# A change to a kernel

A Trainium2 kernel in raw Bass. Each change is traced through the code before it is run; then its result is given, and at the end why.

## The kernel

This version passes the check below. Parts that the changes do not touch are left out, as marked.

~~~python
import concourse.bass as bass
from concourse import mybir
F32 = mybir.dt.float32
BF16 = mybir.dt.bfloat16
F32R = mybir.dt.float32r
U32 = mybir.dt.uint32
ALU = mybir.AluOpType
ACT = mybir.ActivationFunctionType
AX = mybir.AxisListType.X
P = 128
C = 256
CT = C // P
NB, T = 4, 256
TOK = NB * T
TT = TOK // P
HALF = 512
NH = TOK // HALF
# ... lines 18 to 23 left out
def half(h):
    return slice(h * HALF, (h + 1) * HALF)
# ... lines 26 to 31 left out
        self.sem, self.n = nc.alloc_semaphore(name), 0
# ... lines 33 to 35 left out
class Signal:
    def __init__(self, sem, base=0):
        self.sem, self.base, self.total = sem, base, base
    def up(self, n=1):
        self.total += n
        return self.sem
    def at(self, n):
        return self.sem, self.base + n
# ... lines 44 to 46 left out
        self.base = (nc.sbuf_base + 63) // 64 * 64
        self.signals, self.spare, self.kept = {}, [], set()
        self.v_steps, self.a_steps = Steps(nc, "vector_steps"), Steps(nc, "scalar_steps")
        self.fences = nc.alloc_semaphore("stage_fence")
        self.pairs = [nc.alloc_psum_tensor(f"bank{i}", [P, 2, 512], F32) for i in range(4)]
        self.banks = [self.pairs[i // 2][:, i % 2, :] for i in range(8)]
        b = self.buf
        self.XT, self.XC = b("residual", [P, CT, TOK]), b("conditioned", [P, CT, TOK])
        self.ident, self.identb = b("ident", [P, P]), b("identb", [P, P], BF16)
# ... lines 56 to 83 left out
    def at(self, base):
        self.base = base
# ... lines 86 to 98 left out
        at = self.d["vec_offsets"][name] + n
# ... lines 100 to 106 left out
def arrive(k, e):
    e.drain().then_inc(k.fences, 1)
def leave(k, e, n):
    e.wait_ge(k.fences, 4 * n)
def mm(e, out, pairs, start=True, stop=True):
    last = None
    for n, (lhs, rhs) in enumerate(pairs):
        last = e.matmul(out, lhs, rhs, start=start and n == 0, stop=stop and n == len(pairs) - 1, skip_group_check=True)
    return last
# ... lines 116 to 118 left out
def wkv_vector(k, e, jobs, finish=1):
    for at, (l, ct) in enumerate(jobs):
# ... lines 121 to 126 left out
        for b in range(NB):
            dec = k.decay[:, l, ct, b:b + 1]
            now, later = slice(b * T, (b + 1) * T), slice(b * T + 1, (b + 1) * T)
            for x, before, behind in ((k.ekv, k.nf, nb), (k.ek, k.df, db)):
                xs = x[:, ct, now]
                e.tensor_tensor_scan(before[:, later], xs[:, 0:T - 1], dec.to_broadcast([P, T - 1]), 0.0, ALU.add, ALU.mult).then_inc(k.v_steps.sem, 1)
                k.v_tick()
                yield
                e.tensor_tensor_scan(behind[:, now][:, ::-1], dec.to_broadcast([P, T]), xs[:, ::-1], 0.0, ALU.mult, ALU.add).then_inc(k.v_steps.sem, 1)
# ... lines 136 to 166 left out
    l, ct = job
# ... lines 168 to 183 left out
    for l, ct in jobs:
# ... lines 185 to 220 left out
    for ct in range(CT):
# ... lines 222 to 241 left out
def start_sync(k, e):
# ... lines 243 to 246 left out
    e.dma_start(k.ident[:, :], d["ident"]).then_inc(k["load_ident"].up(16), 16)
# ... lines 248 to 257 left out
        e.tensor_scalar(k.kvg[:, :, now], k.kv[:, :, now], k.gain[:, b:b + 1], None, ALU.mult).then_inc(k["side_gained"].up(), 1)
# ... lines 259 to 261 left out
    e.tensor_tensor(k.ekv[:, :, half(h)], k.ek[:, :, half(h)], k.kvg[:, :, half(h)], ALU.mult).then_inc(k["side_weighted"].up(), 1)
def first_exponent(k, e, q):
    h, ct = q // 2, q % 2
# ... lines 265 to 267 left out
def first_scans(k, e, q, x, before, behind, done):
    h, ct = q // 2, q % 2
    for i in range(2):
        b, o = 2 * h + i, ct * HALF + i * T
        dec, xs = k.decay[:, 0, ct, b:b + 1], x[:, ct, b * T:(b + 1) * T]
        e.tensor_tensor_scan(before[:, o + 1:o + T], xs[:, 0:T - 1], dec.to_broadcast([P, T - 1]), 0.0, ALU.add, ALU.mult).then_inc(done.up(), 1)
        e.tensor_tensor_scan(behind[:, o:o + T][:, ::-1], dec.to_broadcast([P, T]), xs[:, ::-1], 0.0, ALU.mult, ALU.add).then_inc(done.up(), 1)
# ... lines 275 to 280 left out
    h, ct = q // 2, q % 2
# ... lines 282 to 291 left out
    h, ct = q // 2, q % 2
# ... lines 293 to 375 left out
def first_den_tensor(k, e, q):
    ct = q % 2
# ... lines 378 to 381 left out
    mm(e, k.banks[2 + ct][:, :], [(k.ident[:, :], a[:, half(ct)]) for a in (k.df, k.nb[1], k.euk)]).then_inc(k["first_den"].up(), 1)
def first_num_tensor(k, e, q):
    ct = q % 2
# ... lines 385 to 387 left out
    mm(e, k.banks[4 + ct][:, :], [(k.ident[:, :], a[:, half(ct)]) for a in (k.nf, k.nb[0], k.db[0])]).then_inc(k["first_num"].up(), 1)
# ... lines 389 to 436 left out
def linear_spread_vector(k, e, p):
# ... lines 438 to 442 left out
    e.tensor_tensor(m.ql[i][:, :, :], q, m.lamq[:, p % 2, :].unsqueeze(1).to_broadcast([P, 2, P]), ALU.mult).then_inc(k["l0_queries"].up(), 1)
    for j in range(m.BY_VECTOR):
        e.tensor_scalar(m.bdq[i][:, j, :], m.qs[i][:, :], m.heads[:, j:j + 1], None, ALU.mult).then_inc(k["l0_queries"].up(), 1)
def linear_vector(k, e):
    m, banks = k.linear, k.banks
# ... lines 448 to 475 left out
    for n in range(m.UNITS + 1):
# ... lines 477 to 490 left out
        if n < m.UNITS and n % 2 == 0:
# ... lines 492 to 495 left out
            e.tensor_tensor(m.kt[s % 2][:, :].rearrange("p (h d) -> p h d", d=16), banks[1][:, 0:P].rearrange("p (h d) -> p h d", d=16),
                            m.lamr[:, tile(t, 8)].unsqueeze(2).to_broadcast([P, 8, 16]), ALU.mult).then_inc(k["l0_rows_out"].up(), 1)
# ... lines 498 to 521 left out
    for ct in range(CT):
# ... lines 523 to 548 left out
def linear_query_scalar(k, e, p):
# ... lines 550 to 554 left out
    e.copy(m.qs[i][:, :], k.banks[0][:, :]).then_inc(k["l0_q_out"].up(), 1)
# ... lines 556 to 558 left out
def linear_key_scalar(k, e, p):
# ... lines 560 to 563 left out
    e.copy(m.kb[p % 2][:, :], k.banks[0][:, :]).then_inc(k["l0_k_out"].up(), 1)
def linear_values_scalar(k, e, n):
# ... lines 566 to 568 left out
    e.copy(k.linear.values(n), k.banks[7][:, tile(n % 2)].rearrange("p (h d) -> p h d", d=16)).then_inc(k["l0_values_out"].up(), 1)
def linear_scalar(k, e):
    m, banks = k.linear, k.banks
# ... lines 572 to 628 left out
def linear_tensor(k, e):
    m, banks = k.linear, k.banks
# ... lines 631 to 649 left out
    for n in range(m.UNITS + 1):
# ... lines 651 to 661 left out
        if n < m.UNITS and n % 2 == 0:
# ... lines 663 to 667 left out
            e.transpose(banks[1][:, 0:P], m.kb[i][:, tile(u)], k.ident[:, :]).then_inc(k["l0_rows"].up(), 1)
# ... lines 669 to 678 left out
        if n == 9:
            e.wait_ge(*k["l0_state_out"].at(5))
            e.wait_ge(*k["ternary_part"].at(2))
            mm(e, banks[1][:, HALF - 1:HALF], [(k.ones[:, :], m.partp[:, 0:1])]).then_inc(k["ternary_sum"].up(), 1)
# ... lines 683 to 719 left out
    for ct in range(CT):
# ... lines 721 to 728 left out
def rows_tensor(k, e, src, n, done):
    for tt in range(TT):
        last = e.transpose(k.banks[6 + tt // 4][0:n, tile(tt % 4)], src[:, tt, :], k.ident[:, :])
        if tt % 4 == 3:
            last.then_inc(done.up(), 1)
def rows_vector(k, e, n, dst, done):
    for h in range(NH):
        e.wait_ge(*done.at(h + 1))
        e.tensor_copy(dst[0:n, half(h)], k.banks[6 + h][0:n, :]).then_inc(k.v_steps.sem, 1)
        last = k.v_tick()
    return last
def pick_top(k, e, scores, taken, hot, revi, tmp, n, after):
    def bc(a):
        return a.unsqueeze(2).to_broadcast([P, TT, n])
    mx, src = tmp[:, 0, :, 0], scores
    e.wait_ge(k.v_steps.sem, after)
# ... lines 745 to 758 left out
class Top1:
    E, F = 8, 512
    FT = F // P
    BLOCKS = TOK // P + E - 1
    NG, ND, NX = 3, 4, 3
    PARTS = 0, 2, 8, BLOCKS
    def __init__(self, k):
# ... lines 766 to 770 left out
        low = k.base
# ... lines 772 to 789 left out
        self.s = [b(f"m0_s{i}", [P, HALF]) for i in range(4)]
# ... lines 791 to 800 left out
def top1_ahead_sync(k, e):
# ... lines 802 to 805 left out
    e.dma_start(m.sorted.rearrange("(s p) c -> p s c", p=P), m.zero[:, :].unsqueeze(1).to_broadcast([P, m.BLOCKS, C])).then_inc(k["m0_cleared"].up(16), 16)
# ... lines 807 to 823 left out
def top1_places(k, e):
    m, banks, E = k.top1, k.banks, k.top1.E
# ... lines 826 to 830 left out
    def wide(a):
        return a[:, :].unsqueeze(2).to_broadcast([P, E, TT])
# ... lines 833 to 838 left out
    e.tensor_tensor(m.place[:, :, :], m.cum[:, :, :], m.tot[:, :, :], ALU.subtract)
# ... lines 840 to 846 left out
    e.tensor_tensor(m.begin[:, :], m.ends[:, :], m.tiles[:, :], ALU.subtract).then_inc(st, 1)
# ... lines 848 to 857 left out
    e.tensor_tensor(m.beyond[:, :, :], m.slots().unsqueeze(2).to_broadcast([P, m.BLOCKS, E]),
                    m.ends[:, :].unsqueeze(1).to_broadcast([P, m.BLOCKS, E]), ALU.is_ge).then_inc(st, 1)
# ... lines 860 to 869 left out
def top1_shared_add(k, e, part):
    for h in range(NH):
        e.wait_ge(*k["m0_shared_down"].at(4 * part + 3 + h))
        for c in range(CT):
            o = k.XT[:, c, half(h)]
            e.tensor_tensor(o, o, k.banks[c * NH + h][:, :], ALU.add).then_inc(k["m0_shared_added"].up(), 1)
def top1_vector(k, e):
    m, banks = k.top1, k.banks
# ... lines 878 to 885 left out
    e.drain().then_inc(k["m0_hot"].up(), 1)
# ... lines 887 to 903 left out
    for h in range(NH):
# ... lines 905 to 914 left out
def top1_scalar(k, e):
    m, banks = k.top1, k.banks
# ... lines 917 to 926 left out
    def x_out(s):
# ... lines 928 to 930 left out
        e.copy(flat(m.xs[s % 2][:, :, :]), banks[0][:, 0:C]).then_inc(k["m0_xs"].up(), 1)
    x_out(0)
    for s in range(m.BLOCKS + 2):
# ... lines 934 to 941 left out
        if o >= 0:
# ... lines 943 to 946 left out
            e.copy(m.o[i][:, :], banks[6 + o % 2][:, 0:C]).then_inc(k["m0_out"].up(), 1)
        o = s - 1
        if 0 <= o < m.BLOCKS:
# ... lines 950 to 952 left out
            e.copy(flat(m.ht[o % 2][:, :, :]), banks[1][:, :]).then_inc(k["m0_ht"].up(), 1)
# ... lines 954 to 986 left out
def top1_tensor(k, e):
    m, banks, F = k.top1, k.banks, k.top1.F
    e.wait_ge(*k["load_m0_router"].at(32))
    token_logits_tensor(k, e, 1, m.wr, m.E, banks[0], k["m0_logits"])
    for tt in range(TT):
        for c in range(CT):
            last = e.transpose(banks[1 + tt // 2][:, tt % 2 * C + c * P:tt % 2 * C + (c + 1) * P], k.XC[:, c, tile(tt)], k.ident[:, :])
# ... lines 994 to 996 left out
    for bank, w in ((banks[6], m.before()), (banks[7], k.ones[:, :])):
# ... lines 998 to 1000 left out
    def shared(n, last):
# ... lines 1002 to 1011 left out
        if o >= last - 4:
            e.wait_ge(*k["m0_shared_product"].at(o + 1))
            for c in range(CT):
                done = mm(e, banks[c * NH + o % 2][:, :], [(m.sd[:, o // 2, tile(c)], m.s[o % 4][:, :])], start=o % 4 < 2, stop=o % 4 >= 2)
# ... lines 1016 to 1018 left out
    def turn_x(s):
# ... lines 1020 to 1022 left out
        for c in range(CT):
            last = e.transpose(banks[0][:, tile(c)], m.xst[:, s, tile(c)], k.ident[:, :])
# ... lines 1025 to 1028 left out
    for s in range(m.BLOCKS + 2):
# ... lines 1030 to 1048 left out
        if 0 <= o < m.BLOCKS:
# ... lines 1050 to 1052 left out
            for j in range(m.FT):
                last = e.transpose(banks[1][:, tile(j)], m.h[o % 2][:, tile(j)], k.ident[:, :])
# ... lines 1055 to 1060 left out
    for h in range(NH):
        e.wait_ge(*k[f"m0_fetched{h}"].at(16 * TT // 2))
        for c in range(CT):
            for x in range(4):
                last = e.transpose(banks[4 + 2 * h + c][:, tile(x)], m.back[:, 4 * h + x, tile(c)], k.ident[:, :])
            last.then_inc(k["m0_back"].up(), 1)
class Banded:
    NG, Q = 16, 16
    W = T // Q
    KEYS = 2 * Q + Q + NG
    NW = HALF // Q
    GROUPS = 2 * TT
    NS = 3
    def __init__(self, k):
        k.at(k.factor_at[2])
        b = k.buf
        self.xn = b("b_xn", [P, CT, TOK])
# ... lines 1078 to 1080 left out
        self.msk32, self.hot32 = b("b_msk32", [P, 2, HALF]), b("b_hot32", [P, P])
        k.at(k.backward_at)
        self.o4 = b("b_o4", [P, 4, TOK])
# ... lines 1084 to 1086 left out
        self.msk = b("b_msk", [P, 2, HALF], BF16)
# ... lines 1088 to 1090 left out
        self.vw = b("b_vw", [P, TOK // 32, C])
        low = k.base
        self.rs = b("b_rs", [P, TOK])
# ... lines 1094 to 1097 left out
        self.qs = b("b_qs", [P, HALF])
        self.rows = k.nc.dram_tensor("b_values", [NB, 3 * self.Q + T, C], F32).ap()
# ... lines 1100 to 1105 left out
def banded_sync(k, e):
# ... lines 1107 to 1114 left out
    e.dma_start(m.rows[:, 0:first, :].rearrange("b r c -> r b c"), m.zero[:, :].unsqueeze(1).to_broadcast([first, NB, C])).then_inc(k["store_b_zero"].up(16), 16)
    e.wait_ge(*k["b_vg_out"].at(1))
    for i in range(2):
        e.dma_start(m.vw[64 * i + 48:64 * i + 64, :, :], m.vg[:, :].unsqueeze(1).to_broadcast([m.NG, TOK // 32, C])).then_inc(k["load_b_vg"].up(16), 16)
    e.wait_ge(*k["store_b_zero"].at(16))
    for b in range(NB):
        e.wait_ge(*k["b_values_out"].at(2 * b + 2))
        e.dma_start(m.rows[b, first:first + T, :].rearrange("(t p) c -> p t c", p=P), m.values()[:, 2 * b:2 * b + 2, :]).then_inc(k[f"store_b_v{b}"].up(16), 16)
    for b in range(NB):
        e.wait_ge(*k[f"store_b_v{b}"].at(16))
        for i in range(2):
            for j in range(3):
                at, to = 64 * i + m.Q * j, m.vw[64 * i + m.Q * j:64 * i + m.Q * (j + 1), 8 * b:8 * b + 8, :]
                for t in range(2):
                    rows = m.rows[b, P * t + at:P * t + at + 64, :].rearrange("(w r) c -> r w c", r=m.Q)
                    e.dma_start(to[:, 4 * t:4 * t + 4, :], rows).then_inc(k[f"load_b_v{b}"].up(16), 16)
def banded_blocks(k, e, n, queries, done):
# ... lines 1132 to 1135 left out
    src = queries[:, tile(g)].rearrange("p (w q) -> p w q", q=m.Q).unsqueeze(2).to_broadcast([P, 8, 8, m.Q])
    own = m.heads[:, :].unsqueeze(1).unsqueeze(3).to_broadcast([P, 8, 8, m.Q])
# ... lines 1138 to 1144 left out
def banded_vector(k, e):
    m, banks = k.banded, k.banks
# ... lines 1147 to 1149 left out
    def wide(i, o):
        return m.st[:, i, o % 4, :].unsqueeze(2).to_broadcast([P, 8, m.KEYS])
    for h in range(NH):
        e.wait_ge(*k["b_mean"].at(h + 1))
        mean = m.rs[:, half(h)].unsqueeze(1).to_broadcast([P, CT, HALF])
        e.tensor_tensor(m.xn[:, :, half(h)], k.XC[:, :, half(h)], mean, ALU.subtract).then_inc(k["b_centred"].up(), 1)
# ... lines 1156 to 1159 left out
    for i in range(2):
        e.tensor_copy(m.kw[i][:, :, 3 * m.Q:], banks[3][:, tile(i, m.NG)].unsqueeze(1).to_broadcast([P, m.NW, m.NG])).then_inc(k["b_kg_out"].up(), 1)
# ... lines 1162 to 1164 left out
    for n in range(m.GROUPS + 1):
# ... lines 1166 to 1174 left out
        if n < m.GROUPS:
# ... lines 1176 to 1182 left out
            e.tensor_tensor(s, scores, wide(0, n), ALU.subtract).then_inc(k["b_shifted"].up(), 1)
# ... lines 1184 to 1190 left out
def banded_keys(k, e, n, bank):
# ... lines 1192 to 1199 left out
    for i in range(3):
        e.copy(kw[:, :, 2 - i:, tile(i, m.Q)], src[:, :, 0:m.W - 2 + i, :]).then_inc(k["b_keys"].up(), 1)
def banded_queries(k, e, n, bank):
# ... lines 1203 to 1206 left out
    e.copy(m.qs[:, :], bank[:, :]).then_inc(k["b_queries"].up(), 1)
def banded_scalar(k, e):
    m, banks = k.banded, k.banks
    for h in range(NH):
# ... lines 1211 to 1214 left out
    for h in range(NH):
# ... lines 1216 to 1219 left out
    for tt in range(TT):
        e.wait_ge(*k["b_values"].at(tt + 1))
        e.copy(m.values()[:, tt, :], banks[tt % 3][:, 0:C]).then_inc(k["b_values_out"].up(), 1)
    banded_keys(k, e, 0, banks[5])
    for n in range(m.GROUPS + 3):
        o = n - 2
        if 0 <= o < m.GROUPS:
# ... lines 1227 to 1229 left out
            e.copy(flat(m.pt[o % 2][:, :, :]), banks[2][:, :]).then_inc(k["b_turned_out"].up(), 1)
# ... lines 1231 to 1243 left out
def banded_out(k, e, o):
# ... lines 1245 to 1251 left out
    for i in range(4):
        rows = slice(32 * i, 32 * i + 32)
        dst = m.o4[rows, 2 * hh:2 * hh + 2, h * HALF + g * P:h * HALF + (g + 1) * P].rearrange("p a (w q) -> p w a q", q=m.Q)
        e.copy(dst, mixed[rows, :, 2 * i:2 * i + 2, :]).then_inc(k["b_out"].up(), 1)
def banded_pool(k, e):
# ... lines 1257 to 1265 left out
    for h in range(NH):
# ... lines 1267 to 1272 left out
def banded_tensor(k, e):
    m, banks = k.banded, k.banks
    for h in range(NH):
# ... lines 1276 to 1301 left out
    for n in range(m.GROUPS + 2):
# ... lines 1303 to 1321 left out
        if o >= 0:
# ... lines 1323 to 1325 left out
            for i in range(4):
                last = e.transpose(banks[2][:, tile(i)], flat(m.s[o % m.NS][:, 2 * i:2 * i + 2, :]), k.ident[:, :])
# ... lines 1328 to 1340 left out
        if o >= 0:
# ... lines 1342 to 1351 left out
            for w in range(8):
                i, j = w % 2, w // 2
                rows = slice(64 * i, 64 * i + 64)
                last = e.matmul(out[:, i, tile(j)], m.vw[rows, 16 * h + 4 * g + j, tile(hh)], m.pt[o % 2][rows, j, :], start=True, stop=True, skip_group_check=True)
# ... lines 1356 to 1359 left out
class Lora:
# ... lines 1361 to 1364 left out
    def __init__(self, k):
        k.at(k.high)
        b, E, F, FT = k.buf, self.E, self.F, self.FT
        low = k.base
        k.at(k.ahead)
        self.wr, self.revi = b("r_wr", [P, CT, E]), b("r_revi", [P, TT, E])
        k.at(low)
        self.w1, self.w3, self.w2 = b("r_w1", [P, CT, F]), b("r_w3", [P, CT, F]), b("r_w2", [P, FT, C])
        self.b1, self.b3, self.a2, self.b2 = b("r_b1", [P, CT, F]), b("r_b3", [P, CT, F]), b("r_a2", [P, FT, C]), b("r_b2", [P, CT, C])
# ... lines 1374 to 1380 stand in the diff
        self.st = b("r_st", [P, 4, TT])
        k.at(low)
        after = k.base
        k.at(k.factor_at[2])
        self.maskx = b("r_maskx", [P, 2, CT, HALF])
        k.at(after)
# ... lines 1387 to 1392 stand in the diff
    def order(self):
        out = []
        for ft in range(self.FT + 1):
            if ft < self.FT:
                out.append((ft, 0))
            if ft > 0:
                out.append((ft - 1, 1))
        return out
def lora_ahead_sync(k, e):
    m, d = k.lora, k.d
    e.dma_start(m.wr[:, :, :], d["r_router"]).then_inc(k["load_r_router"].up(16), 16)
# ... lines 1404 to 1412 stand in the diff
    m, banks, E = k.lora, k.banks, k.lora.E
    def bc(a, n=E):
        return a.unsqueeze(2).to_broadcast([P, TT, n])
# ... lines 1416 to 1421 stand in the diff
    e.tensor_reduce(st[:, 0, :], pr, AX, ALU.max).then_inc(k.v_steps.sem, 1)
    settled()
    e.tensor_tensor(pr, pr, bc(st[:, 0, :]), ALU.subtract).then_inc(k["r_shifted"].up(), 1)
    e.wait_ge(*k["r_exp"].at(1))
    e.tensor_reduce(st[:, 0, :], pr, AX, ALU.add).then_inc(k.v_steps.sem, 1)
# ... lines 1427 to 1438 left out
        e.tensor_reduce(st[:, i, :], m.tmp[:, 1, :, 0:8], AX, ALU.add).then_inc(k.v_steps.sem, 1)
        settled()
    e.tensor_tensor(st[:, 2, :], st[:, 0, :], st[:, 1, :], ALU.add).then_inc(k.v_steps.sem, 1)
    settled()
    e.reciprocal(st[:, 2, :], st[:, 2, :]).then_inc(k.v_steps.sem, 1)
# ... lines 1444 to 1452 stand in the diff
        for c in range(CT):
            e.wait_ge(*k["r_spread_out"].at(6 * h + 2 * c + 2))
            if h:
                e.wait_ge(*k["r_down"].at(2))
            e.tensor_tensor(m.md[c][:, :], m.maskx[:, 1, c, :], m.maskx[:, 0, c, :], ALU.subtract).then_inc(k.v_steps.sem, 1)
# ... lines 1458 to 1463 left out
        for x, (ft, i) in enumerate(units):
# ... lines 1465 to 1472 left out
            if x == 0:
                e.wait_ge(*k["r_spread_out"].at(6 * h + 6))
# ... lines 1475 to 1493 left out
            e.wait_ge(*k["r_down"].at(2 * h + c + 1))
            add_residual(k, e, h, c, banks[m.DOWN[h][c]])
def lora_scalar(k, e):
    m, banks = k.lora, k.banks
# ... lines 1498 to 1504 stand in the diff
            e.wait_ge(*k["r_low_sum"].at(2))
        for c in range(CT):
# ... lines 1507 to 1512 stand in the diff
        for x, (ft, i) in enumerate(units):
            n = 14 * h + x
            e.wait_ge(*k["r_up"].at(n + 1))
            before = [y for y in range(x) if units[y][1] == i]
            if before:
                e.wait_ge(*k["r_weighted"].at(14 * h + before[-1] + 1))
            e.activation(m.sl[i][:, :], banks[2 * (ft % 2)][:, :], ACT.Silu).then_inc(k["r_gate"].up(), 1)
            if x:
                step(background, 4)
# ... lines 1522 to 1527 stand in the diff
            e.wait_ge(*k["r_down"].at(2 * h))
        for ft in range(m.FT):
            e.wait_ge(*k["r_weighted"].at(14 * h + max(at[ft, 0], at[ft, 1]) + 1))
            e.tensor_tensor(m.ys[:, ft, :], m.y[0][ft % 3][:, :], m.y[1][ft % 3][:, :], ALU.add).then_inc(k["r_y_sum"].up(), 1)
def lora_tensor(k, e):
# ... lines 1533 to 1539 stand in the diff
        for b, w in zip(m.LOW[h][c], (m.a1, m.a3)):
# ... lines 1541 to 1550 stand in the diff
    def low(h, ft, i):
        e.wait_ge(*k["r_weighted"].at(14 * h + at[ft, i] + 1))
        for c in range(CT):
            last = e.matmul(banks[4 + 2 * i + c][:, :], m.a2[:, ft, tile(c)], m.y[i][ft % 3][:, :], start=ft == 0, stop=ft == FT - 1, skip_group_check=True)
        last.then_inc(k["r_second"].up(), 1)
    def down(h, c):
        bank = banks[m.DOWN[h][c]][:, :]
# ... lines 1558 to 1562 left out
    def body(h):
        for x, (ft, i) in enumerate(units):
            b = 2 * (ft % 2)
            if i == 0:
                if ft >= 2:
                    e.wait_ge(*k["r_product"].at(14 * h + at[ft - 2, 1] + 1))
                if ft >= 2:
                    base(h, ft)
# ... lines 1571 to 1576 left out
                low(h, ft, 0)
                if ft > 0:
                    low(h, ft - 1, 1)
        low(h, FT - 1, 1)
    low_products(0, 0)
# ... lines 1582 to 1597 stand in the diff
    spread_masks(1, 0)
    e.wait_ge(*k["r_low_sum"].at(2))
    spread_masks(1, 1)
    down(0, 0)
    e.wait_ge(*k["r_spread_out"].at(10))
    low_products(1, 0)
    spread_weights(1)
    down(0, 1)
    e.wait_ge(*k["r_spread_out"].at(12))
    base(1, 1)
# ... lines 1608 to 1614 left out
class Grouped:
    D, KV, R = 128, 4, 4
    SC = float(128) ** -0.5
    STEPS = 4 * NH
# ... lines 1619 to 1621 left out
    def __init__(self, k):
# ... lines 1623 to 1625 left out
        self.sq, self.turn = [b(f"g_sq{i}", [P, HALF]) for i in range(2)], [b(f"g_turn{i}", [P, HALF]) for i in range(2)]
        self.rs = b("g_rs", [P, R + 1, HALF])
# ... lines 1628 to 1630 left out
        q, v, self.mean = b("g_q0", [P, R + 1, HALF]), b("g_v0", [P, HALF]), b("g_mean", [P, CT * (R + 1)])
        assert k.lora.first < k.base - 32 and k.base <= k.lora.first + 4 * TOK
        k.at(k.lora.first + 4 * TOK)
        self.wqk = b("g_wqk", [P, CT, (R + 1) * D])
        self.q, self.th = [q, b("g_q1", [P, R + 1, HALF])], [b(f"g_th{i}", [P, R, HALF]) for i in range(2)]
        self.v, self.st = [v, b("g_v1", [P, HALF])], b("g_st", [P, 3, 2 * self.UNITS])
        self.pp = [b(f"g_p{i}", [P, self.W]) for i in range(self.UNITS)]
        self.pt = [b(f"g_pt{i}", [P, HALF]) for i in range(2)]
        self.end = k.base
def both(a):
    return a.rearrange("p (b t) -> p b t", b=2)
def table(a):
    return a.unsqueeze(1).to_broadcast([a.shape[0], 2, T])
def grouped_ahead_sync(k, e):
    m, d = k.grouped, k.d
    e.wait_ge(*k["r_spread"].at(12))
# ... lines 1647 to 1710 left out
def grouped_centre(k, e, g):
# ... lines 1712 to 1718 left out
    e.tensor_tensor(heads, heads, m.mean[:, :].unsqueeze(2).to_broadcast([P, CT * (m.R + 1), D]), ALU.subtract).then_inc(k["g_centred"].up(), 1)
# ... lines 1720 to 1727 left out
def grouped_rotate(k, e, f, j):
# ... lines 1729 to 1743 left out
    e.tensor_tensor(o, o, turn[:, :], ALU.subtract if j < 4 else ALU.add).then_inc(k["g_rotated"].up(), 1)
# ... lines 1745 to 1775 left out
def grouped_add(k, e, l, c):
# ... lines 1777 to 1779 left out
    if l >= m.STEPS - 2 and c == CT - 1:
        e.drain().then_inc(k["residual"].up(), 1)
# ... lines 1782 to 1873 left out
    bank = k.banks[(9 * f + j) % 2]
# ... lines 1875 to 1906 left out
def grouped_turned_out(k, e, a, b, j):
# ... lines 1908 to 1911 left out
    e.copy(m.pt[n % 2][:, :], grouped_turned_bank(k, a, n)[:, :]).then_inc(k["g_turned_out"].up(), 1)
# ... lines 1913 to 2003 left out
    bank = grouped_free(k, e, f, j)
# ... lines 2005 to 2008 left out
    bank = grouped_free(k, e, f, 5 + i)
# ... lines 2010 to 2018 left out
        at = (f % 2) * 4 + x
# ... lines 2020 to 2031 left out
    bank = k.banks[3 + n % 2]
# ... lines 2033 to 2037 left out
def grouped_transpose(k, e, a, b, j):
# ... lines 2039 to 2044 left out
    for hd in range(m.R):
        last = e.transpose(grouped_turned_bank(k, a, n)[:, tile(hd)], m.pp[4 * b + hd][:, tile(j)], k.ident[:, :])
# ... lines 2047 to 2123 left out
class Quantised:
    I = 704
# ... lines 2126 to 2129 left out
    def __init__(self, k):
        b, I, IT, ROWS = k.buf, self.I, self.IT, self.ROWS
# ... lines 2132 to 2135 left out
        low = k.base
# ... lines 2137 to 2172 left out
def quantised_weights(k, e, i):
# ... lines 2174 to 2177 left out
    else:
        src, dst, inv = m.w2f[:, :, :], m.w2t[:, :, :], m.inv[:, 2 * m.I:m.ROWS * P].unsqueeze(1).to_broadcast([P, m.IT, C])
# ... lines 2180 to 2195 left out
def quantised_vector(k, e):
    m, banks, I = k.quantised, k.banks, k.quantised.I
    e.wait_ge(*k["load_q_scales"].at(16))
    for n in range(TT + 7):
        tt = n - 7
        if 0 <= tt < TT:
# ... lines 2202 to 2206 left out
            if tt % 4 == 3:
                e.drain().then_inc(k["residual"].up(), 1)
# ... lines 2209 to 2242 left out
def quantised_scalar(k, e):
    m, banks, I = k.quantised, k.banks, k.quantised.I
    pb = [banks[5][:, :].bitcast(BF16), banks[6][:, :].bitcast(BF16)]
    for n in range(TT + 6):
        tt = n - 5
        if 0 <= tt < TT:
# ... lines 2249 to 2252 left out
            e.copy(flat(m.hqt[i][:, 0:m.IT - 1, :]), pb[1][:, 0:(m.IT - 1) * P]).then_inc(k["q_ht_out"].up(), 1)
            e.copy(m.hqt[i][0:64, m.IT - 1, :], pb[1][0:64, (m.IT - 1) * P:m.IT * P]).then_inc(k["q_ht_out"].up(), 1)
        tt = n - 2
        if 0 <= tt < TT:
# ... lines 2257 to 2260 left out
            e.copy(flat(m.xqt[i][:, :, :]), pb[0][:, 0:C]).then_inc(k["q_xt_out"].up(), 1)
        tt = n
        if 0 <= tt < TT:
# ... lines 2264 to 2266 left out
            e.copy(m.xt[tt % 2][:, :], banks[4][:, 0:C]).then_inc(k["q_rows_out"].up(), 1)
# ... lines 2268 to 2297 left out
    m, banks, I = k.quantised, k.banks, k.quantised.I
# ... lines 2299 to 2352 left out
class Selective:
    EI, N, ET = 512, 16, 4
# ... lines 2355 to 2365 left out
        self.bc3, self.pick3 = b("s_bc3", [6 * N, TOK], BF16), b("s_pick3", [6 * N, 2 * N], BF16)
        self.rs, self.r1 = b("s_rs", [P, TOK]), b("s_r1", [P, TOK])
        self.rest = [b(f"s_rest{i}", [2 * N, HALF]) for i in range(2)]
        self.middle = [b(f"s_middle{i}", [2 * N, HALF], BF16) for i in range(2)]
# ... lines 2370 to 2389 left out
    bank, n = k.banks[4 * h + et][:, :].rearrange("p (b t) -> p b t", b=2), 3 * (4 * h + et)
# ... lines 2391 to 2396 left out
def selective_rows(k, e):
    m, N = k.selective, k.selective.N
    bank, rest, middle = k.banks[4][0:2 * N, :], m.rest[0][:, :], m.middle[0][:, :]
# ... lines 2400 to 2403 left out
    e.tensor_tensor(rest, bank, m.bc3[0:2 * N, half(0)], ALU.subtract).then_inc(k.v_steps.sem, 1)
    e.wait_ge(k.v_steps.sem, k.v_tick())
    e.tensor_copy(middle, rest).then_inc(k.v_steps.sem, 1)
    e.wait_ge(k.v_steps.sem, k.v_tick())
    e.tensor_tensor(rest, rest, middle, ALU.subtract).then_inc(k.v_steps.sem, 1)
# ... lines 2409 to 2425 left out
def selective_vector(k, e):
    m, banks, N, ET = k.selective, k.banks, k.selective.N, k.selective.ET
    for i in range(3):
        e.tensor_copy(m.pick3[2 * N * i:2 * N * (i + 1), :], k.ident[0:2 * N, 0:2 * N]).then_inc(k["s_picks"].up(), 1)
# ... lines 2430 to 2471 left out
    for ct in range(CT):
        selective_add(k, e, 1, ct)
def selective_scalar(k, e):
    m, banks, ET, N = k.selective, k.banks, k.selective.ET, k.selective.N
# ... lines 2476 to 2483 left out
    def low_out(h):
        e.wait_ge(*k["s_low"].at(h + 1))
        e.copy(m.r1[:, half(h)], banks[5 if h else 0][:, :]).then_inc(k["s_low_out"].up(), 1)
# ... lines 2487 to 2498 left out
    def pair_out(p):
        e.wait_ge(*k["s_spread_b"].at(2 * p + 2))
        e.copy(m.rep[:, 2 * p:2 * p + 2, :], k.pairs[3][:, :, :]).then_inc(k["s_rep"].up(2), 2)
    def spread_out(r):
# ... lines 2503 to 2505 left out
        e.copy(m.rep[:, r % 16, :], banks[7][:, :]).then_inc(k["s_rep"].up(), 1)
    def decays(n):
        h, et, np = m.JOBS[n]
# ... lines 2509 to 2548 left out
    e.copy(m.rest[1][:, :], banks[4][0:2 * N, :]).then_inc(k["s_late_rows"].up(), 1)
    pair_out(2)
    for n in range(len(m.JOBS)):
        if n >= 2:
            decays(n)
        if n == 2:
            pair_out(3)
            for et in range(ET):
                e.activation(m.diag[:, et, :], k.ident[:, :], ACT.Copy, scale=k.vcol("s_wd", et)).then_inc(k["s_diag"].up(), 1)
# ... lines 2558 to 2560 left out
        if n == 8:
            e.wait_ge(*k["s_late_rows"].at(1))
            e.copy(m.bc3[0:2 * N, half(1)], m.rest[1][:, :]).then_inc(k["s_late_high"].up(), 1)
        if n == 13:
            e.wait_ge(*k["s_late_rest"].at(1))
            e.copy(m.middle[1][:, :], m.rest[1][:, :]).then_inc(k["s_late_middle"].up(), 1)
            e.copy(m.bc3[2 * N:4 * N, half(1)], m.rest[1][:, :]).then_inc(k["s_late_middle"].up(), 1)
        if n == 22:
            e.wait_ge(*k["s_late_rest"].at(2))
            e.copy(m.bc3[4 * N:6 * N, half(1)], m.rest[1][:, :]).then_inc(k["s_rows_late"].up(), 1)
# ... lines 2571 to 2590 left out
def selective_pool(k, e):
# ... lines 2592 to 2602 left out
    for n, (h, et, np) in enumerate(m.JOBS):
        if n == 10:
            e.wait_ge(*k["s_late_high"].at(1))
            e.tensor_tensor(m.rest[1][:, :], m.rest[1][:, :], m.bc3[0:2 * N, half(1)], ALU.subtract).then_inc(k["s_late_rest"].up(), 1)
        if n == 16:
            e.wait_ge(*k["s_late_middle"].at(2))
            e.tensor_tensor(m.rest[1][:, :], m.rest[1][:, :], m.middle[1][:, :], ALU.subtract).then_inc(k["s_late_rest"].up(), 1)
# ... lines 2610 to 2626 left out
        e.tensor_tensor(m.bu[n % m.NBU][:, :, :], m.rep[:, 2 * np:2 * np + 2, :],
                        m.du[:, et, half(h)].unsqueeze(1).to_broadcast([P, 2, HALF]), ALU.mult).then_inc(k["s_input"].up(), 1)
# ... lines 2629 to 2632 left out
def selective_tensor(k, e):
    m, banks, ET, N = k.selective, k.banks, k.selective.ET, k.selective.N
    def spread_b(r):
# ... lines 2636 to 2640 left out
        mm(e, banks[7][:, :], [(m.pick3[:, x:x + 1].to_broadcast([6 * N, P]), m.bc3[:, half(r // 16)])]).then_inc(k["s_spread_b"].up(), 1)
    def spread_pair(p):
        if p:
            e.wait_ge(*k["s_rep"].at(2 * p))
        for i in range(2):
            x = 2 * p + i
            last = e.matmul(banks[6 + i][:, :], m.pick3[:, x:x + 1].to_broadcast([6 * N, P]), m.bc3[:, half(0)], start=True, stop=True, skip_group_check=True)
        last.then_inc(k["s_spread_b"].up(2), 2)
    def spread_c(n):
        h, et, np = m.JOBS[n]
        for i in range(2):
            x = N + 2 * np + i
            last = e.matmul(banks[4 + i][:, :], m.pick3[:, x:x + 1].to_broadcast([6 * N, P]), m.bc3[:, half(h)], start=True, stop=True, skip_group_check=True)
# ... lines 2654 to 2661 left out
    def rows(h):
# ... lines 2663 to 2674 left out
    for h in range(NH):
# ... lines 2676 to 2685 left out
    rows(0)
# ... lines 2687 to 2690 left out
    rows(1)
# ... lines 2692 to 2694 left out
    for n in range(last + 1):
# ... lines 2696 to 2712 left out
        if n:
# ... lines 2714 to 2719 left out
            for i in range(2):
                summed = e.matmul(banks[6][:, :], k.ident[:, :], m.bu[(n - 1) % m.NBU][:, i, :], start=np == 0 and i == 0,
# ... lines 2722 to 2756 left out
    for ct in range(CT):
        project(1, ct, ET - 1)
class Top4:
    E, I, K = 16, 176, 4
    Q = E * I // P
    SI = 2 * I
    SHARED = 3 * NH
    UNITS = SHARED + Q * NH
    def __init__(self, k):
# ... lines 2766 to 2770 left out
        self.rows, self.rows3 = b("e_rows", [E, TOK]), b("e_rows3", [96, TOK], BF16)
        self.lg = b("e_lg", [P, TT, 2 * E])
        self.pr, self.bi, self.hot, self.tk = [b(n, [P, TT, E]) for n in ("e_pr", "e_bi", "e_hot", "e_tk")]
        self.tmp, self.st, self.middle = b("e_tmp", [P, 2, TT, 16]), b("e_st", [P, TT]), b("e_middle", [E, TOK], BF16)
# ... lines 2775 to 2777 left out
        self.xs = [b(f"e_xs{i}", [P, CT, TOK], F32R) for i in range(2)]
        self.sel, self.selb = [b(f"e_sel{j}", [96, P]) for j in range(4)], [b(f"e_selb{j}", [96, P], BF16) for j in range(2)]
        self.cf = [b(f"e_cf{j}", [P, HALF]) for j in range(4)]
        self.s = [b(f"e_s{i}", [P, HALF]) for i in range(4)]
        self.h = [[b(f"e_h{i}{j}", [P, HALF], F32R) for j in range(2)] for i in range(4)]
    def shared_rows(self, n):
        return min(P, self.SI - (n // NH) * P)
# ... lines 2785 to 2791 left out
def top4_sync(k, e):
    m, d = k.top4, k.d
    for q in range(m.Q):
# ... lines 2795 to 2800 left out
        e.dma_start(m.sel[j][:, :], d["e_sel"][q // 2, q % 2]).then_inc(k[f"load_e_weights{j}"].up(16), 16)
def top4_loaded(k, e, q):
    e.wait_ge(*k[f"load_e_weights{q % 4}"].at(48 * (q // 4 + 1)))
def top4_pick(k, e, q):
# ... lines 2805 to 2808 left out
    e.tensor_copy(m.selb[q % 2][:, :], m.sel[q % 4][:, :]).then_inc(k["e_picked"].up(), 1)
def top4_product(k, e, n):
    m = k.top4
    rows = m.shared_rows(n) if n < m.SHARED else P
    s = m.s[n % 4][0:rows, :]
    e.wait_ge(*k["e_gate"].at(n + 1))
    e.tensor_tensor(s, s, k.banks[5 + 2 * (n % 2)][0:rows, :], ALU.mult).then_inc(k["e_product"].up(), 1)
    return s
def top4_vector(k, e):
    m, banks, E = k.top4, k.banks, k.top4.E
    pr, bi, hot, tk, st = m.pr[:, :, :], m.bi[:, :, :], m.hot[:, :, :], m.tk[:, :, :], m.st
    def bc(a):
        return a.unsqueeze(2).to_broadcast([P, TT, E])
    def rowb(n):
        return m.srow[:, n, :].unsqueeze(1).to_broadcast([P, TT, E])
    def settled():
        e.wait_ge(k.v_steps.sem, k.v_tick())
    for h in range(NH):
        e.wait_ge(*k["e_x_high"].at(h + 1))
        e.tensor_tensor(m.xs[1][:, :, half(h)], k.XC[:, :, half(h)], m.xs[0][:, :, half(h)], ALU.subtract).then_inc(k["e_x_low"].up(), 1)
# ... lines 2829 to 2836 left out
    e.tensor_tensor(pr, pr, bc(st[:, :]), ALU.subtract).then_inc(k["e_shifted"].up(), 1)
# ... lines 2838 to 2855 left out
    r = m.rows[:, :]
    for h in range(NH):
        e.wait_ge(*k["e_rows_turned"].at(h + 1))
        e.tensor_copy(r[:, half(h)], banks[2 + h][0:E, :]).then_inc(k["e_rows_out"].up(), 1)
    e.wait_ge(*k["e_rows_out"].at(NH))
    e.wait_ge(*k["e_zeroed"].at(1))
    e.tensor_copy(m.rows3[0:E, :], r).then_inc(k.v_steps.sem, 1)
    settled()
    e.tensor_tensor(r, r, m.rows3[0:E, :], ALU.subtract).then_inc(k.v_steps.sem, 1)
    settled()
    e.tensor_copy(m.middle[:, :], r).then_inc(k.v_steps.sem, 1)
    settled()
    e.tensor_copy(m.rows3[32:32 + E, :], m.middle[:, :])
    e.tensor_tensor(r, r, m.middle[:, :], ALU.subtract).then_inc(k.v_steps.sem, 1)
    settled()
    e.tensor_copy(m.rows3[64:64 + E, :], r).then_inc(k["e_rows_ready"].up(), 1)
    top4_pick(k, e, 0)
    for n in range(m.K - 1, m.UNITS + 1):
        x = n - 1 - m.SHARED
        if x >= 0:
            hi, lo = m.h[x % 4]
            e.wait_ge(*k["e_hidden_high"].at(x + 1))
            e.tensor_tensor(lo[:, :], m.s[(n - 1) % 4][:, :], hi[:, :], ALU.subtract).then_inc(k["e_hidden_low"].up(), 1)
# ... lines 2879 to 2887 left out
    for h in range(NH):
        e.wait_ge(*k["e_down"].at(m.UNITS - 1 + h))
        for c in range(CT):
            add_residual(k, e, h, c, banks[c * NH + h])
def top4_split(k, e, q):
# ... lines 2893 to 2896 left out
    e.copy(m.wsp[q % 2][0][:, :, :, :], m.wgu[q % 4][:, :, :, :]).then_inc(k["e_weights_high"].up(), 1)
    if q >= 4:
        e.wait_ge(*k["e_down"].at(m.SHARED + 2 * (q - 4) + 2))
    e.copy(m.wdsp[q % 4][0][:, :], m.wd[q % 4][:, :]).then_inc(k["e_weights_high"].up(), 1)
def top4_scalar(k, e):
    m, banks, E = k.top4, k.banks, k.top4.E
    pr = m.pr[:, :, :]
    for h in range(NH):
        conditioned(k, e, 7, h)
        e.copy(m.xs[0][:, :, half(h)], k.XC[:, :, half(h)]).then_inc(k["e_x_high"].up(), 1)
# ... lines 2907 to 2913 left out
    def spread_out(n):
        x = n - m.SHARED
        if 0 <= x < m.UNITS - m.SHARED:
# ... lines 2917 to 2919 left out
            e.copy(m.cf[x % 4][:, :], banks[4 + 2 * (n % 2)][:, :]).then_inc(k["e_spread_out"].up(), 1)
    for n in range(m.UNITS + 1):
        x = n - 1 - m.SHARED
        if x >= 0:
# ... lines 2924 to 2926 left out
            e.copy(m.h[x % 4][0][:, :], m.s[(n - 1) % 4][:, :]).then_inc(k["e_hidden_high"].up(), 1)
        if n < m.UNITS:
            rows = m.shared_rows(n) if n < m.SHARED else P
# ... lines 2930 to 2936 left out
            e.activation(m.s[n % 4][0:rows, :], banks[4 + 2 * (n % 2)][0:rows, :], ACT.Silu).then_inc(k["e_gate"].up(), 1)
# ... lines 2938 to 2940 left out
def top4_pool(k, e):
    m = k.top4
    e.memset(m.rows3[:, :], 0.0).then_inc(k["e_zeroed"].up(), 1)
    for q in range(m.Q):
        e.wait_ge(*k["e_weights_high"].at(2 * q + 1))
        e.tensor_tensor(m.wsp[q % 2][1][:, :, :, :], m.wgu[q % 4][:, :, :, :], m.wsp[q % 2][0][:, :, :, :], ALU.subtract).then_inc(k["e_weights_low"].up(), 1)
        e.wait_ge(*k["e_weights_high"].at(2 * q + 2))
        e.tensor_tensor(m.wdsp[q % 4][1][:, :], m.wd[q % 4][:, :], m.wdsp[q % 4][0][:, :], ALU.subtract).then_inc(k["e_weights_low"].up(), 1)
def top4_tensor(k, e):
    m, banks = k.top4, k.banks
# ... lines 2951 to 2953 left out
    def spread(n):
        x = n - m.SHARED
        if 0 <= x < m.UNITS - m.SHARED:
# ... lines 2957 to 2960 left out
            mm(e, banks[4 + 2 * (n % 2)][:, :], [(m.selb[x // 2 % 2][:, :], m.rows3[:, half(x % 2)])]).then_inc(k["e_spread"].up(), 1)
    for n in range(m.UNITS + 2):
        if n < m.UNITS:
            gate, up, h = banks[4 + 2 * (n % 2)], banks[5 + 2 * (n % 2)], n % 2
            if n < m.SHARED:
                if n >= 2:
                    e.wait_ge(*k["e_product"].at(n - 1))
                f, rows, x = (n // 2) * P, m.shared_rows(n), [k.XC[:, c, half(h)] for c in range(CT)]
                mm(e, gate[0:rows, :], [(m.sg[:, c, f:f + rows], x[c]) for c in range(CT)])
                mm(e, up[0:rows, :], [(m.sg[:, c, m.SI + f:m.SI + f + rows], x[c]) for c in range(CT)]).then_inc(k["e_up"].up(), 1)
# ... lines 2971 to 2981 left out
        if n == 3:
            e.wait_ge(*k["e_coefficients"].at(1))
            for tt in range(TT):
                turned = e.transpose(banks[2 + tt // 4][0:m.E, tile(tt % 4)], m.pr[:, tt, :], k.ident[:, :])
# ... lines 2986 to 2988 left out
            e.wait_ge(*k["e_rows_out"].at(NH))
        for o in (() if n < 3 else (0, 1) if n == 3 else (n - 2,)):
# ... lines 2991 to 2996 left out
            for c in range(CT):
                if o < m.SHARED:
                    rows = m.shared_rows(o)
                    pairs = [(m.sd[0:rows, o // 2, tile(c)], m.s[o % 4][0:rows, :])]
# ... lines 3001 to 3003 left out
                last = mm(e, banks[c * NH + h][:, :], pairs, start=o < 2, stop=o >= m.UNITS - 2)
# ... lines 3005 to 3007 left out
def build_program(nc, d, out):
# ... lines 3009 to 3080 left out
    for h in range(NH):
# ... lines 3082 to 3084 left out
def _constants(np):
    c = {}
    c["ident"] = np.eye(128, dtype=np.float32)
    c["l0_dist"] = (np.arange(128)[:, None] - np.arange(129)[None, :]).astype(np.float32)
    c["l0_steps"] = -np.arange(128, dtype=np.float32)
    for n in (8, 16):
        c[f"revi{n}"] = np.broadcast_to((n - np.arange(n)).astype(np.float32), (128, 8, n)).copy()
    late = np.ones((8, 8), np.float32)
    late[:, 0] = 0.0
    c["m0_const"] = np.concatenate([np.broadcast_to(np.arange(15, dtype=np.float32), (128, 15)), np.arange(128, dtype=np.float32)[:, None],
                                    np.broadcast_to(late.reshape(64), (128, 64)), np.triu(np.ones((128, 128), np.float32), 1)], 1)
    c["sel16"] = np.broadcast_to(np.eye(16, dtype=np.float32)[:, :, None], (16, 16, 128)).copy()
# ... lines 3097 to 3099 left out
    mask = np.where(seen, 0.0, -1e30).astype(np.float32)[:, None, None, :].repeat(2, 1).repeat(8, 2)
    mask[:, 0, 0, 0:32] = -1e30
    mask[:, 0, 2, 0:16] = -1e30
    mask[16:] = 0.0
    c["b_mask"] = mask.reshape(128, 2, 512)
    c["b_hot"] = (j % 16 == i).astype(np.float32)
# ... lines 3106 to 3120 stand in the diff
    c["rope_sin"] = np.concatenate([np.sin(fr), -np.sin(fr)], 0).astype(np.float32)
    es = np.zeros((11, 2, 96, 128), np.float32)
    for f in range(16 * 176):
        for part in range(3):
            es[f // 256, (f // 128) % 2, 32 * part + f // 176, f % 128] = 1.0
    c["e_sel"] = es
    return c
def _layout(inputs, np):
# ... lines 3129 to 3152 left out
    ofs, at = {}, 0
# ... lines 3154 to 3173 left out
    r["r_a1"], r["r_a3"] = km(a["L1_ffn_A1"].reshape(256, 256).T), km(a["L1_ffn_A3"].reshape(256, 256).T)
# ... lines 3175 to 3186 left out
    r["q_rows1"] = km(np.concatenate([w1, np.zeros((128, 256), np.float32)], 0))
    r["q_rows2"] = km(w2)
    r["q_w1"] = km(w1.T)
    r["q_w2"] = km(np.concatenate([w2.T, np.zeros((64, 256), np.float32)], 0))
# ... lines 3191 to 3203 left out
    r["e_shared_down"] = km(np.concatenate([sd, np.zeros((32, 256), np.float32)], 0))
# ... lines 3205 to 3220 left out
~~~

## The check

Each version is built for the chip and then run in the instruction-level simulator with its race detector on. The run must end, and the outputs must be finite and agree with the reference within bounds. A version can fail by a data race, a semaphore race, a deadlock, NaN or inf, wrong values, a read of memory that it has not written, or a refusal by the build. The simulator fills memory that was never written with NaN and refuses most reads of bytes that still belong to an earlier tile.

## Change 1, to the kernel above

~~~diff
--- before.py
+++ after.py
@@ -1374,7 +1374,8 @@
         self.first = k.base
         self.rows = b("r_rows", [18, TOK])
         self.a1, self.a3 = b("r_a1", [P, CT, C]), b("r_a3", [P, CT, C])
-        self.sel, self.selx = b("r_sel", [18, 2, P]), b("r_selx", [18, 2, CT, P])
+        self.selx = b("r_selx", [18, 2, CT, P], BF16)
+        self.rows3, self.pick3 = b("r_rows3", [96, TOK], BF16), b("r_pick3", [96, 32], BF16)
         low = k.base
         self.pr = b("r_pr", [P, TT, E])
         self.hot, self.tmp = b("r_hot", [P, TT, 18]), b("r_tmp", [P, 2, TT, 16])
@@ -1387,6 +1388,10 @@
         self.rwb = b("r_rwb", [P, 2, HALF])
         self.am = [[b(f"r_am{i}{j}", [P, CT, HALF]) for j in range(2)] for i in range(2)]
         self.ys = b("r_ys", [P, FT, HALF])
+        after = k.base
+        k.at(after - 4 * HALF)
+        self.middle = b("r_middle", [18, TOK], BF16)
+        k.at(after)
         self.y = [[b(f"r_y{i}{j}", [P, HALF]) for j in range(3)] for i in range(2)]
         self.sl = [b(f"r_sl{i}", [P, HALF]) for i in range(2)]
         self.md, self.u2, self.u3 = self.sl, self.am[0][0], [self.am[0][1][:, c, :] for c in range(CT)]
@@ -1404,9 +1409,8 @@
     e.dma_start(m.revi[:, :, :], d["revi8"]).then_inc(k["load_r_router"].up(16), 16)
 def lora_sync(k, e):
     m, d = k.lora, k.d
-    for a, name in ((m.a1, "r_a1"), (m.a3, "r_a3"), (m.sel, "r_sel")):
+    for a, name in ((m.a1, "r_a1"), (m.a3, "r_a3")):
         e.dma_start(a[:, :, :], d[name]).then_inc(k["load_r_first"].up(16), 16)
-    e.dma_start(m.selx[:, :, :, :], d["r_selx"]).then_inc(k["load_r_first"].up(16), 16)
     for a, name in ((m.w1, "r_w1"), (m.w3, "r_w3"), (m.b1, "r_b1"), (m.b3, "r_b3"), (m.a2, "r_a2"), (m.b2, "r_b2"), (m.w2, "r_w2")):
         e.dma_start(a[:, :, :], d[name]).then_inc(k["load_r"].up(16), 16)
 def lora_vector(k, e):
@@ -1416,6 +1420,10 @@
     def settled():
         e.wait_ge(k.v_steps.sem, k.v_tick())
     pr, st, hot = m.pr[:, :, :], m.st, m.hot
+    for i in range(3):
+        e.tensor_copy(m.pick3[32 * i:32 * (i + 1), :], k.ident[0:32, 0:32]).then_inc(k["r_tables"].up(), 1)
+    e.tensor_copy(m.selx[:, :, :, :].rearrange("r i c (q p) -> r (i c q) p", p=32),
+                  k.ident[0:18, 0:16].unsqueeze(2).to_broadcast([18, 16, 32])).then_inc(k["r_tables"].up(), 1)
     e.wait_ge(*k["r_logits"].at(1))
     e.tensor_copy(flat(pr), banks[6][:, 0:TT * E]).then_inc(k.v_steps.sem, 1)
     settled()
@@ -1444,9 +1452,10 @@
     settled()
     for i in range(2):
         e.tensor_tensor(hot[:, :, 16 + i], st[:, i, :], st[:, 2, :], ALU.mult).then_inc(k["r_hot"].up(), 1)
-    n = rows_vector(k, e, 18, m.rows, k["r_rows_turned"])
-    e.wait_ge(k.v_steps.sem, n)
-    e.drain().then_inc(k["r_rows_ready"].up(), 1)
+    e.wait_ge(*k["r_zeroed"].at(1))
+    for h in range(NH):
+        e.wait_ge(*k["r_rows_turned"].at(h + 1))
+        e.tensor_copy(m.rows3[0:18, half(h)], banks[6 + h][0:18, :]).then_inc(k["r_rows_high"].up(), 1)
     units = m.order()
     for h in range(NH):
         background = wkv_vector(k, e, [(4 + h, 0), (4 + h, 1)])
@@ -1498,7 +1507,9 @@
     e.wait_ge(*k["r_shifted"].at(1))
     e.activation(m.pr[:, :, :], m.pr[:, :, :], ACT.Exp).then_inc(k["r_exp"].up(), 1)
     units = m.order()
-    e.wait_ge(*k["r_rows_ready"].at(1))
+    for h in range(NH):
+        e.wait_ge(*k["r_rows_high"].at(h + 1))
+        e.copy(m.rows[:, half(h)], banks[6 + h][0:18, :]).then_inc(k["r_rows_kept"].up(), 1)
     for h in range(NH):
         background = wkv_scalar(k, e, [(4 + h, 0), (4 + h, 1)])
         if h:
@@ -1507,6 +1518,12 @@
             for i in range(2):
                 e.wait_ge(*k["r_spread"].at(6 * h + 2 * c + i + 1))
                 e.copy(m.maskx[:, i, c, :], banks[m.SELX[h][c][i]][:, :]).then_inc(k["r_spread_out"].up(), 1)
+        if h == 0:
+            e.wait_ge(*k["r_rest"].at(1))
+            e.copy(m.middle[:, :], m.rows[:, :]).then_inc(k["r_middle"].up(), 1)
+            e.copy(m.rows3[32:50, :], m.rows[:, :]).then_inc(k["r_middle"].up(), 1)
+            e.wait_ge(*k["r_rest"].at(2))
+            e.copy(m.rows3[64:82, :], m.rows[:, :]).then_inc(k["r_rows_parts"].up(), 1)
         for i in range(2):
             e.wait_ge(*k["r_spread"].at(6 * h + 4 + i + 1))
             e.copy(m.rwb[:, i, :], banks[m.SEL[h][i]][:, :]).then_inc(k["r_spread_out"].up(), 1)
@@ -1522,6 +1539,12 @@
         run_out(background)
 def lora_pool(k, e):
     m = k.lora
+    e.memset(m.rows3[:, :], 0.0).then_inc(k["r_zeroed"].up(), 1)
+    e.wait_ge(*k["r_rows_kept"].at(2))
+    e.wait_ge(*k["r_rows_high"].at(2))
+    e.tensor_tensor(m.rows[:, :], m.rows[:, :], m.rows3[0:18, :], ALU.subtract).then_inc(k["r_rest"].up(), 1)
+    e.wait_ge(*k["r_middle"].at(2))
+    e.tensor_tensor(m.rows[:, :], m.rows[:, :], m.middle[:, :], ALU.subtract).then_inc(k["r_rest"].up(), 1)
     for h in range(NH):
         at = {u: n for n, u in enumerate(m.order())}
         if h:
@@ -1533,7 +1556,7 @@
     m, banks, FT = k.lora, k.banks, k.lora.FT
     e.wait_ge(*k["load_r_router"].at(32))
     token_logits_tensor(k, e, 3, m.wr, m.E, banks[6], k["r_logits"])
-    e.wait_ge(*k["load_r_first"].at(64))
+    e.wait_ge(*k["load_r_first"].at(32))
     units = m.order()
     at = {u: n for n, u in enumerate(units)}
     def low_products(h, c):
@@ -1541,10 +1564,10 @@
             mm(e, banks[b][:, :], [(w[:, x, tile(c)], k.XC[:, x, half(h)]) for x in range(CT)]).then_inc(k["r_low"].up(), 1)
     def spread_masks(h, c):
         for i, b in enumerate(m.SELX[h][c]):
-            mm(e, banks[b][:, :], [(m.selx[:, i, c, :], m.rows[:, half(h)])]).then_inc(k["r_spread"].up(), 1)
+            mm(e, banks[b][:, :], [(m.selx[:, i, c, :], m.rows3[0:18, half(h)])]).then_inc(k["r_spread"].up(), 1)
     def spread_weights(h):
         for i, b in enumerate(m.SEL[h]):
-            mm(e, banks[b][:, :], [(m.sel[:, i, :], m.rows[:, half(h)])]).then_inc(k["r_spread"].up(), 1)
+            mm(e, banks[b][:, :], [(m.pick3[:, 16 + i:17 + i].to_broadcast([96, P]), m.rows3[:, half(h)])]).then_inc(k["r_spread"].up(), 1)
     def base(h, ft):
         for j, w in enumerate((m.w1, m.w3)):
             mm(e, banks[2 * (ft % 2) + j][:, :], [(w[:, c, tile(ft)], k.XC[:, c, half(h)]) for c in range(CT)], stop=False)
@@ -1582,16 +1605,19 @@
     low_products(0, 1)
     e.wait_ge(*k["r_hot"].at(2))
     rows_tensor(k, e, m.hot, 18, k["r_rows_turned"])
-    e.wait_ge(*k["r_rows_ready"].at(1))
+    e.wait_ge(*k["r_tables"].at(4))
+    e.wait_ge(*k["r_rows_high"].at(1))
     spread_masks(0, 0)
+    e.wait_ge(*k["r_rows_high"].at(2))
+    e.wait_ge(*k["r_rows_kept"].at(2))
     spread_masks(0, 1)
     e.wait_ge(*k["load_r"].at(112))
     e.wait_ge(*k["r_spread_out"].at(2))
     base(0, 0)
-    e.wait_ge(*k["r_spread_out"].at(4))
-    spread_weights(0)
     e.wait_ge(*k["r_low_masked"].at(8))
     base(0, 1)
+    e.wait_ge(*k["r_rows_parts"].at(1))
+    spread_weights(0)
     body(0)
     e.wait_ge(*k["r_product"].at(14))
     base(1, 0)
@@ -3106,15 +3132,6 @@
     c["b_heads"] = (i // 16 == np.arange(8)[None, :]).astype(np.float32)
     diag = np.where(j <= i, 0.0, -1e30).astype(np.float32)
     c["causal"] = np.concatenate([diag, np.zeros((128, 128), np.float32), diag], 1)
-    sel = np.zeros((18, 2, 128), np.float32)
-    sel[16, 0], sel[17, 1] = 1.0, 1.0
-    c["r_sel"] = sel
-    selx = np.zeros((18, 2, 2, 128), np.float32)
-    for k in range(2):
-        for ct in range(2):
-            for p in range(128):
-                selx[8 * k + ct * 4 + p // 32, k, ct, p] = 1.0
-    c["r_selx"] = selx
     inv = 1.0 / 1000000.0 ** (np.arange(0, 128, 2, dtype=np.float32) / 128)
     fr = np.outer(inv, np.arange(256, dtype=np.float32)).astype(np.float32)
     c["rope_cos"] = np.concatenate([np.cos(fr), np.cos(fr)], 0).astype(np.float32)
~~~

### Trace

**Step 1. The hunks.**
1. `Lora.__init__`: `sel` goes, `selx` becomes BF16, new BF16 `rows3` [96, TOK] and `pick3` [96, 32].
2. New BF16 `middle` [18, TOK] at `after - 4 * HALF`, over the end of `ys`.
3. `lora_sync`: loads of `sel` and `selx` go; `load_r_first` gets two DMAs.
4. `lora_vector`: three copies into `pick3`, one into `selx`, from `k.ident`; signal `r_tables`.
5. `lora_vector`: `rows_vector` and `r_rows_ready` go; banks 6 and 7 are copied into `rows3[0:18]`; `r_zeroed`, `r_rows_high`.
6. `lora_scalar`: banks 6 and 7 are copied into `rows`; `r_rows_kept`.
7. `lora_scalar`, h = 0: `middle`, `rows3[32:50]`, `rows3[64:82]`; `r_rest`, `r_middle`, `r_rows_parts`.
8. `lora_pool`: memset of `rows3`, two subtractions on `rows`.
9. `lora_tensor`: `load_r_first` wait 64 becomes 32.
10. `spread_masks` reads `rows3[0:18]`; `spread_weights` reads `pick3` and `rows3`.
11. New waits; `spread_weights(0)` moves behind `base(0, 1)`; the wait `r_spread_out.at(4)` goes.
12. Constants `r_sel` and `r_selx` go.

**Step 2. Layout.** Bytes per partition after `a3`: before, `sel` 1024 + `selx` 2048 = 3072; now `selx` 1024 + `rows3` 2048 + `pick3` 64 = 3136. Growth is 64 bytes. `rows` stays at `self.first`, so `k.lora.first + 4 * TOK` in `Grouped` still marks the end of `rows`; `g_wqk` starts over `a1` and, of the three tables, reaches `selx`. `grouped_ahead_sync` opens with `r_spread.at(12)`: per half 2 + 2 + 2 increments, so 12 is the last matmul of `spread_weights(1)`, the last reader of `rows3`. That count is unchanged.

**Step 3. `selx` values.** The old table held 1 where the row equals `8k + 4ct + p // 32`. The new index `(i c q)` is j = 8i + 4c + q, and the source gives `ident[r, j]` repeated 32 times. For i = 1, c = 1, q = 3: j = 15, row 15; old formula 8 + 4 + 3 = 15. Rows 16 and 17 receive zeros. The tables agree. The rows selected are the first 16 of `hot`, selection flags by their use; the lines that write them are left out.

**Step 4. `pick3` values and operands.** `pick3[32i + r, x] = ident[r, x]`, so column 16 holds ones at partitions 16, 48, 80 and column 17 at 17, 49, 81. Those are rows 16 and 17 of the three parts at 0, 32, 64, and the matmul sums high + middle + low, about 24 bits. Each copy has one SBUF input and starts at 0, 32 or 64. Both matmul operands are BF16, begin at partition 0 and span 96 (or 18) partitions. Partitions 18:32, 50:64, 82:96 of `rows3` are written by the memset, so no NaN enters the sum. TensorE waits `r_tables.at(4)` before the first use of either table.

**Step 5. The PSUM reads of banks 6 and 7.** Can VectorE and ScalarE meet in one bank? Vector reads bank 6 and raises `r_rows_high` to 1; ScalarE waits for 1 before bank 6, while Vector is on bank 7; ScalarE waits for 2 before bank 7. Each bank has one reader at a time. The memset precedes Vector's writes through `r_zeroed.at(1)`, and every later writer of `rows3` follows through `r_rest`.

**Step 6. The split chain.** Pool waits `r_rows_kept` 2 and `r_rows_high` 2, subtracts, `r_rest` = 1. ScalarE writes `middle` and `rows3[32:50]`, `r_middle` = 2. Pool waits 2, overwrites `rows`, `r_rest` = 2; its own earlier write is ordered through that round trip. ScalarE writes `rows3[64:82]`, `r_rows_parts` = 1, and TensorE waits for it. ScalarE's first writes of `rows` are covered by `r_rows_kept.at(2)`. Both Pool inputs start at partition 0 in SBUF.

**Step 7. `middle` over `ys`.** `middle` is 2048 bytes, the last `ft` slice of `ys`. The printed writer of `ys` is Pool's `r_y_sum` add, after Pool's read of `middle` in program order and behind `r_weighted`, which needs `rwb`, hence `spread_weights(0)`, `r_rows_parts` and `r_rest.at(2)`. A semaphore chain thus orders them. Whether the setup buffers at `low` reach these bytes cannot be summed, since `k.buf` is left out; `hot` was last read by the transposes before `r_rows_turned`.

**Step 8. Does TensorE overwrite banks 6 or 7 too early?** Before, all spreads waited `r_rows_ready`. Now `spread_masks(0, 0)` waits only `r_rows_high.at(1)`, while Vector may still read bank 7 and ScalarE banks 6 and 7. The definitions of `SELX`, `SEL` and `LOW` are left out. What is printed: `base(0, 0)` writes banks 0 and 1 behind `r_spread_out.at(2)`, which frees `SELX[0][0]`; this points to banks 0 and 1 for the first pair. `spread_masks(0, 1)` stands behind `r_rows_high.at(2)` and `r_rows_kept.at(2)`, which frees 6 and 7. No printed line shows a conflict.

**Step 9. The removed wait `r_spread_out.at(4)`.** It guarded `spread_weights(0)` against the copies out of `SELX[0][1]`. ScalarE issues those copies before the block of hunk 7, and `r_rows_parts` is raised by a later ScalarE instruction. The Trainium skill, in "PSUM — Partial Sum Buffer", states that the ScalarE queue is strict FIFO and that an increment attached to an instruction fires on its completion; the reads of the earlier copies therefore lie before count 1. `base(0, 1)` on banks 2 and 3 also stood behind the removed wait; it keeps `r_low_masked.at(8)`, and Vector reaches the c = 1 masking only after `r_spread_out.at(6h + 2c + 2)` = 4. The order survives by that path, provided count 8 includes c = 1, whose lines are left out.

**Step 10. Deadlock?** `spread_weights(0)` now follows `r_low_masked.at(8)`. Before, it did not. Does that count need `rwb`? The printed wait for `r_spread_out.at(6h + 6)` sits in the unit loop at x == 0, after the c loop. ScalarE's wait for `r_spread` 5 comes after `r_rows_parts`, which needs only Pool and ScalarE. Pool's new waits need only the row copies. `r_spread` still counts in the order masks, masks, weights, and `r_spread_out` likewise. No cycle appears.

**Step 11. Remaining counts.** Two DMAs give `load_r_first` = 32, the full total. `r_rows_ready` has no printed user left. Six signals are added and one goes; the allocator has a `spare` list whose lines are left out. `r_rows_high` is raised by two Vector copies and awaited at 1 and 2.

**Step 12. Weighing.** Values, counts and the split chain hold on the printed lines, and no fault certain on every schedule was found. The riskiest new access is `spread_masks(0, 0)` behind `r_rows_high.at(1)` alone; it is closed for the second pair by `r_rows_kept.at(2)`, and for the first by the bank reuse that `r_spread_out.at(2)` implies. Next comes the bank reuse of `spread_weights(0)`, closed by `r_rows_parts.at(1)` through queue order, which a race detector could treat more strictly. The forecast is a pass, with a data race as the likeliest alternative.

Verdict before the run: it passes the check (chance of passing: 66 in 100).

### Result

The version passed the check. It also gave the right result on a Trainium2 chip.

## Why change 1 passed

A near version failed with a data race:

~~~text
PsumBankConflict: PSUM bank conflict (core 0): Activation READ(bank3) and the earlier DVE READ(bank3) both use PSUM bank 6, partitions 0-31, and nothing orders them: the earlier instruction is DVE instruction #487 and engine Activation is only synchronized with DVE instructions through #486.
Prior Instruction I-4206 : DVE TensorCopy wait:S[side_gained]>=10 out=[dt.bfloat16@r_rows3_192_set:[[1024, 18], [1, 512]]] in=[dt.float32@bank3_set:[[1024, 18], [1, 512]]]  update:S[first_back]++1
Current Instruction I-4558 : ACT TensorCopy wait:S[side_gained]>=10 out=[dt.float32@r_rows_188_set:[[1024, 18], [1, 512]]] in=[dt.float32@bank3_set:[[1024, 18], [1, 512]]]  update:S[side_weighted]++1
~~~

From that version to this one:

~~~diff
--- before.py
+++ after.py
@@ -1509,5 +1509,5 @@
     units = m.order()
     for h in range(NH):
-        e.wait_ge(*k["r_rows_turned"].at(h + 1))
+        e.wait_ge(*k["r_rows_high"].at(h + 1))
         e.copy(m.rows[:, half(h)], banks[6 + h][0:18, :]).then_inc(k["r_rows_kept"].up(), 1)
     for h in range(NH):
~~~

The change makes two engines read the same PSUM banks. VectorE copies `banks[6 + h][0:18, :]` into `m.rows3[0:18, half(h)]` and ScalarE copies the same bank into `m.rows[:, half(h)]`, both in partitions 0-31. The Trainium skill, in "PSUM — Partial Sum Buffer", states the deciding rule: two engines on one bank and quadrant at once collide, read against read included.

The line that keeps it right is ScalarE's `e.wait_ge(*k["r_rows_high"].at(h + 1))`. That signal is attached to the Vector copy itself. At count 1 ScalarE takes bank 6 while VectorE may be on bank 7; at count 2 it takes bank 7. The transposes stay ordered too, since each Vector copy waits `r_rows_turned.at(h + 1)`.

The near version waited on `r_rows_turned` instead. Both copies then depended on TensorE, and nothing ordered them against each other. The message names the pair: I-4206 on DVE writes `r_rows3_192_set`, I-4558 on ACT writes `r_rows_188_set`, both read `bank3_set` and carry the same wait, `S[side_gained]>=10`. `bank3` is the pair tensor holding banks 6 and 7, and Activation is synchronized only through DVE #486, one short of #487. Message and skill page agree. By that page the overlap would likely give wrong reads on a chip; the near version there is not run.

The trace in hindsight. Step 5 decided it: it asked whether VectorE and ScalarE meet in banks 6 and 7 and closed with the `r_rows_high` waits at 1 and 2. Step 12 ranked other accesses as riskier.

Two steps hold false statements, neither of which changes the verdict. Step 11 counts six added signals, but the diff adds seven: `r_tables`, `r_zeroed`, `r_rows_high`, `r_rows_kept`, `r_rest`, `r_middle` and `r_rows_parts`. Step 10 says that `r_rows_parts` needs only Pool and ScalarE and that Pool's new waits need only the row copies, but ScalarE raises `r_middle` and `r_rows_parts` behind its waits for `r_spread` 1 to 4, which TensorE raises; those matmuls stand before `spread_weights(0)`, so no cycle follows.

Step 8 rested on a guess about the left-out `SELX`, step 9 on the left-out lines behind `r_low_masked.at(8)`, step 7 on `k.buf`, steps 3 and 11 on unseen writers and the allocator. The pass settles these for the checker: no conflict at `spread_masks(0, 0)` or `spread_weights(0)`, no race on the bytes that `middle` shares with `ys`, enough semaphores. The chip run gave right values.

To carry over. When a change gives one PSUM bank a second reading engine, check that the second reader is ordered after the first reader's copy, as here by a wait on a signal attached to that copy; a shared wait on the matmul or transpose that filled the bank does not keep two reads of one bank and quadrant apart.
